# A change to a kernel

A Trainium2 kernel in Tile. Each change is traced through the code before it is run; then its result is given, and at the end why.

## The inputs

From the reference program:

~~~python
kernel_name = 'mk_adj_resnorm_d1_adj_256_054488'
def setup_inputs(seed: int = 0):
    np.random.seed(seed)
    _w = jnp.asarray
    def _rec_inputs():
        import jax
        import jax.numpy as jnp
        _gk = jax.random.key(seed)
        x = -7.109e-05 + 0.9999 * jax.random.normal(jax.random.fold_in(_gk, 1), (8, 2048, 256), jnp.float32)
        _a = jax.random.bernoulli(jax.random.fold_in(_gk, 2), 0.00390625, (2048, 2048))
        _a = jnp.logical_or(_a, jnp.swapaxes(_a, -1, -2))
        _a = jnp.logical_or(_a, jnp.eye(2048, dtype=bool))
        adj = _a.astype(jnp.int32)
        return x, adj
    x, adj = _rec_inputs()
    def _L0_gnn_setup():
        import jax, jax.numpy as jnp
        import numpy as np
        EPS = 1e-05
        def _layernorm(x, g, b):
            mu = jnp.mean(x, axis=-1, keepdims=True)
            var = jnp.mean(jnp.square(x - mu), axis=-1, keepdims=True)
            return (x - mu) * jax.lax.rsqrt(var + EPS) * g + b
        key = jax.random.key(seed)
        ks = jax.random.split(key, 8)
        F, N, C, H = (4096, 64, 256, 8)
        x = jax.random.normal(ks[0], (F, N, C), dtype=jnp.float32)
        adj = jax.random.randint(ks[1], (N, N), 0, 2, dtype=jnp.int32)
        adj = jnp.maximum(adj, jnp.eye(N, dtype=jnp.int32))
        s = 1.0 / np.sqrt(C)
        w_qkv = jax.random.normal(ks[2], (C, 3 * C), dtype=jnp.float32) * s
        w1 = jax.random.normal(ks[3], (C, C), dtype=jnp.float32) * s
        b1 = jnp.zeros((C,), dtype=jnp.float32)
        w2 = jax.random.normal(ks[4], (C, C), dtype=jnp.float32) * s
        b2 = jnp.zeros((C,), dtype=jnp.float32)
        ln1_g = jnp.ones((C,), jnp.float32)
        ln1_b = jnp.zeros((C,), jnp.float32)
        ln2_g = jnp.ones((C,), jnp.float32)
        ln2_b = jnp.zeros((C,), jnp.float32)
        return {'x': x, 'adj': adj, 'w_qkv': w_qkv, 'ln1_g': ln1_g, 'ln1_b': ln1_b, 'ln2_g': ln2_g, 'ln2_b': ln2_b, 'w1': w1, 'b1': b1, 'w2': w2, 'b2': b2}
    _L0_gnn_all = _L0_gnn_setup()
    _L0_gnn_in = {k: v for k, v in _L0_gnn_all.items() if k in ('w_qkv', 'ln1_g', 'ln1_b', 'ln2_g', 'ln2_b', 'w1', 'b1', 'w2', 'b2', )}
    del _L0_gnn_all
    return {
        "x": x,
        "adj": adj,
        "L0_gnn_w_qkv": _L0_gnn_in["w_qkv"],
        "L0_gnn_ln1_g": _L0_gnn_in["ln1_g"],
        "L0_gnn_ln1_b": _L0_gnn_in["ln1_b"],
        "L0_gnn_ln2_g": _L0_gnn_in["ln2_g"],
        "L0_gnn_ln2_b": _L0_gnn_in["ln2_b"],
        "L0_gnn_w1": _L0_gnn_in["w1"],
        "L0_gnn_b1": _L0_gnn_in["b1"],
        "L0_gnn_w2": _L0_gnn_in["w2"],
        "L0_gnn_b2": _L0_gnn_in["b2"],
    }
~~~

## The kernel

This version passes the check below.

~~~python
import math
from collections import deque
from contextlib import ExitStack
import concourse.bass as bass
import concourse.tile as tile
from concourse import mybir
from concourse._compat import with_exitstack
from concourse.masks import make_identity
F32 = mybir.dt.float32
BF16 = mybir.dt.bfloat16
I32 = mybir.dt.int32
F8 = mybir.dt.float8e5
AF = mybir.ActivationFunctionType
ALU = mybir.AluOpType
AX = mybir.AxisListType
P = 128
H = 8
D = 32
CH = 512
EPS = 1e-5
RS_MIN = 1e-19
RS_MAX = 1e25
MASKED = -57344.0
BIG = 2.0 ** 64
LOWEST = -3.0e38
def stats(nc, small, t, mhalf):
    st = small.tile([P, nc.vector.BN_STATS_DIM], F32, name="st")
    nc.vector.bn_stats(st, t)
    mv = small.tile([P, nc.vector.BN_AGGR_DIM], F32, name="mv")
    nc.vector.bn_aggr(mv, st)
    rs = small.tile([P, 1], F32, name="rs")
    nc.gpsimd.tensor_scalar(rs, mv[:, 1:2], EPS, 1.0, op0=ALU.add, op1=ALU.mult)
    nc.gpsimd.tensor_tensor(rs, rs, mhalf, ALU.pow)
    return mv, rs
def normalize(nc, dst, t, mv, rs):
    nc.vector.tensor_scalar(dst, t, mv[:, 0:1], rs, op0=ALU.subtract, op1=ALU.mult)
@with_exitstack
def fast_path(ctx, tc, cst, x, adj, out, RS):
    nc = tc.nc
    F, N, C = x.shape
    NT, NCK, TPC, MB = N // P, N // CH, CH // P, N // P
    mkp = ctx.enter_context(tc.tile_pool(name="mkp", bufs=1))
    ld = ctx.enter_context(tc.tile_pool(name="ld", bufs=5))
    kp = ctx.enter_context(tc.tile_pool(name="kp", bufs=NCK + 1))
    qp = ctx.enter_context(tc.tile_pool(name="qp", bufs=NCK + 1))
    vp = ctx.enter_context(tc.tile_pool(name="vp", bufs=NCK + 1))
    pp = ctx.enter_context(tc.tile_pool(name="pp", bufs=6))
    ap = ctx.enter_context(tc.tile_pool(name="ap", bufs=1))
    work = ctx.enter_context(tc.tile_pool(name="work", bufs=1))
    op = ctx.enter_context(tc.tile_pool(name="op", bufs=1))
    small = ctx.enter_context(tc.tile_pool(name="small", bufs=6))
    ps_s = ctx.enter_context(tc.tile_pool(name="ps_s", bufs=3, space=bass.MemoryType.PSUM))
    ps_o = ctx.enter_context(tc.tile_pool(name="ps_o", bufs=1, space=bass.MemoryType.PSUM))
    ps_d = ctx.enter_context(tc.tile_pool(name="ps_d", bufs=1, space=bass.MemoryType.PSUM))
    ctx.enter_context(tc.manual_schedule())
    ident, identb, wqkv, w1s, w2s = cst["ident"], cst["identb"], cst["wqkv"], cst["w1s"], cst["w2s"]
    def load_x(f, c):
        t = ld.tile([P, TPC, C], F32, name="in")
        nc.sync.dma_start(t, x[f, c * CH:(c + 1) * CH, :].rearrange("(j p) c -> p j c", p=P))
        return t
    mask = mkp.tile([P, MB, N], F8, name="mask")
    def turn_mask(qc, mc):
        cv = ld.tile([P, TPC, CH], BF16, name="in")
        for half in range(2):
            t = ld.tile([P, 2, CH], I32, name="in")
            q0 = qc * CH + half * 2 * P
            nc.sync.dma_start(t, adj[q0:q0 + 2 * P, mc * CH:(mc + 1) * CH].rearrange("(j p) m -> p j m", p=P))
            nc.vector.tensor_scalar(cv[:, 2 * half:2 * half + 2, :], t, 0.0, MASKED, op0=ALU.is_le, op1=ALU.mult)
        yield
        yield
        ps = ps_s.tile([P, TPC, CH], BF16, name="s")
        for r in range(TPC):
            for j in range(TPC):
                nc.tensor.transpose(ps[:, r, j * P:(j + 1) * P], cv[:, j, r * P:(r + 1) * P], identb)
        nc.scalar.copy(mask[:, mc * TPC:(mc + 1) * TPC, qc * CH:(qc + 1) * CH], ps, saturate=False)
        yield
    QT, KT, V = {}, {}, {}
    def project(f, c):
        xc = load_x(f, c)
        yield
        xT = work.tile([P, 2, CH], F32, name="turned")
        ps = ps_s.tile([P, 2, CH], F32, name="s")
        for a in range(2):
            for j in range(TPC):
                nc.tensor.transpose(ps[:, a, j * P:(j + 1) * P], xc[:, j, a * P:(a + 1) * P], ident)
        nc.scalar.copy(xT, ps)
        yield
        for store, pool, name, k0 in ((KT, kp, "kT", C), (QT, qp, "qT", 0)):
            ps = ps_s.tile([P, 2, CH], F32, name="s")
            for g in range(2):
                for a in range(2):
                    nc.tensor.matmul(ps[:, g, :], wqkv[:, a, k0 + g * P:k0 + (g + 1) * P], xT[:, a, :],
                                     start=(a == 0), stop=(a == 1))
            store[f, c] = pool.tile([P, 2, CH], F32, name=name)
            nc.scalar.copy(store[f, c], ps)
            yield
        ps = ps_s.tile([P, 2, CH], F32, name="s")
        psv = ps.rearrange("p a (b c) -> p (a b) c", c=C)
        for j in range(TPC):
            for a in range(2):
                nc.tensor.matmul(psv[:, j, :], xT[:, a, j * P:(j + 1) * P], wqkv[:, a, 2 * C:],
                                 start=(a == 0), stop=(a == 1))
        V[f, c] = vp.tile([P, TPC, C], F32, name="v")
        nc.scalar.copy(V[f, c], psv)
        yield
    PT, O, DEN, OT, DT, ACC = {}, {}, {}, {}, {}, {}
    def scores(item):
        f, qc, g, mb = item
        pt = PT[item] = pp.tile([P, 4, CH], F32, name="p")
        ps2 = [ps_s.tile([P, 2, CH], F32, name="s") for _ in range(2)]
        for half in (1, 0):
            for j in range(2):
                r = D * (2 * half + j)
                nc.tensor.matmul(ps2[half][:, j, :], KT[f, mb // TPC][r:r + D, g, (mb % TPC) * P:(mb % TPC + 1) * P],
                                 QT[f, qc][r:r + D, g, :], start=True, stop=True)
        for half, ps in enumerate(ps2):
            nc.vector.tensor_tensor(pt[:, 2 * half:2 * half + 2, :], ps,
                                    mask[:, mb, qc * CH:(qc + 1) * CH][:, None, :].to_broadcast([P, 2, CH]), ALU.add)
        nc.scalar.activation(pt, pt, AF.Exp, scale=1.0 / math.sqrt(D))
    POOLED = (0, 1, 4, 7, 10)
    MOVED = (2, 5, 8, 11)
    ALONE = [m for m in range(MB) if m not in POOLED + MOVED]
    LAST = MB - 1
    def values(item):
        f, qc, g, mb = item
        grp = (f, qc, g)
        if mb == 0:
            O[grp] = ps_o.tile([P, CH], F32, name="o")
            DEN[grp] = ps_d.tile([P, CH], F32, name="den")
        pt = PT[item]
        for h in range(4):
            r = D * h
            nc.tensor.matmul(O[grp][r:r + D, :], V[f, mb // TPC][:, mb % TPC, g * P + r:g * P + r + D], pt[:, h, :],
                             start=(mb == 0), stop=(mb == LAST))
        if mb == POOLED[1]:
            ACC[grp] = ap.tile([P, 4, CH], F32, name="acc")
            nc.gpsimd.tensor_tensor(ACC[grp], PT.pop((f, qc, g, POOLED[0])), PT.pop(item), ALU.add)
        elif mb in POOLED[2:]:
            nc.gpsimd.tensor_tensor(ACC[grp], ACC[grp], PT.pop(item), ALU.add)
        elif mb in MOVED[1:]:
            nc.gpsimd.dma_start(PT[f, qc, g, MOVED[0]], PT.pop(item), accum_op=ALU.add)
        terms = [PT.pop(item)] if mb in ALONE else []
        if mb == LAST:
            terms += [ACC.pop(grp), PT.pop((f, qc, g, MOVED[0]))]
        for n, term in enumerate(terms):
            for h in range(4):
                r = D * h
                nc.tensor.matmul(DEN[grp][r:r + D, :], cst["ones"], term[:, h, :],
                                 start=(mb == ALONE[0]), stop=(n == 2))
        if mb == LAST:
            OT[grp] = op.tile([P, CH], F32, name=f"oT{g}")
            nc.scalar.copy(OT[grp], O.pop(grp))
            DT[grp] = op.tile([P, CH], F32, name=f"dT{g}")
            nc.scalar.copy(DT[grp], DEN.pop(grp))
    def norm_stats(t):
        mv = small.tile([P, TPC, nc.vector.BN_AGGR_DIM], F32, name="mv")
        for j in range(TPC):
            st = small.tile([P, nc.vector.BN_STATS_DIM], F32, name="st")
            nc.vector.bn_stats(st, t[:, j, :])
            nc.vector.bn_aggr(mv[:, j, :], st)
        rs = small.tile([P, TPC], F32, name="rs")
        nc.gpsimd.tensor_scalar(rs, mv[:, :, 1], EPS, 1.0, op0=ALU.add, op1=ALU.mult)
        nc.gpsimd.tensor_tensor(rs, rs, cst["mhalf"], ALU.pow)
        return mv, rs
    def norm(t, mv, rs):
        nb = small.tile([P, TPC], F32, name="nb")
        nc.vector.scalar_tensor_tensor(nb, mv[:, :, 0], -1.0, rs, op0=ALU.mult, op1=ALU.mult)
        for j in range(TPC):
            nc.scalar.activation(t[:, j, :], t[:, j, :], AF.Identity, bias=nb[:, j:j + 1], scale=rs[:, j:j + 1])
    def rows(v):
        return v[:, None, :].to_broadcast([P, TPC, C])
    def tail(f, qc):
        xs = load_x(f, qc)
        rs_c = RS[:, f * NCK + qc, :].rearrange("p (j h) -> p j h", h=H)
        pd = ps_s.tile([P, 2, CH], F32, name="s")
        for g in range(2):
            dT = DT.pop((f, qc, g))
            for j in range(TPC):
                nc.tensor.transpose(pd[:, g, j * P:(j + 1) * P], dT[:, j * P:(j + 1) * P], ident)
        for g in range(2):
            nc.vector.reciprocal(rs_c[:, :, 4 * g:4 * g + 4], pd[:, g, :].rearrange("p (j c) -> p j c", c=P)[:, :, ::D])
        yield
        po = ps_s.tile([P, 2, CH], F32, name="s")
        pov = po.rearrange("p a (b c) -> p (a b) c", c=C)
        for g in range(2):
            oT = OT.pop((f, qc, g))
            for j in range(TPC):
                nc.tensor.transpose(pov[:, j, g * P:(g + 1) * P], oT[:, j * P:(j + 1) * P], ident)
        y = work.tile([P, TPC, C], F32, name="y")
        for j in range(TPC):
            nc.vector.tensor_tensor(y[:, j, :].rearrange("p (h d) -> p h d", d=D),
                                    pov[:, j, :].rearrange("p (h d) -> p h d", d=D),
                                    rs_c[:, j, :, None].to_broadcast([P, H, D]), ALU.mult)
        nc.gpsimd.tensor_tensor(y, y, xs, ALU.add)
        yield
        yield
        mv, rs = norm_stats(y)
        yield
        yield
        norm(y, mv, rs)
        yield
        py = ps_s.tile([P, 2, CH], F32, name="s")
        for a in range(2):
            for j in range(TPC):
                nc.tensor.transpose(py[:, a, j * P:(j + 1) * P], y[:, j, a * P:(a + 1) * P], ident)
        yT = work.tile([P, 2, CH], F32, name="turned")
        for a in range(2):
            nc.scalar.activation(yT[:, a, :], py[:, a, :], AF.Identity, bias=cst["be1c"][:, a:a + 1],
                                 scale=cst["g1c"][:, a:a + 1])
        nc.gpsimd.tensor_tensor(y, y, rows(cst["g1r"]), ALU.mult)
        nc.gpsimd.tensor_tensor(y, y, rows(cst["be1b2r"]), ALU.add)
        yield
        ph = ps_s.tile([P, 2, CH], F32, name="s")
        for d in range(2):
            for a in range(2):
                nc.tensor.matmul(ph[:, d, :], w1s[:, a, d * P:(d + 1) * P], yT[:, a, :], start=(a == 0), stop=(a == 1))
        hT = work.tile([P, 2, CH], F32, name="hT")
        for d in range(2):
            nc.scalar.activation(hT[:, d, :], ph[:, d, :], AF.Relu, bias=cst["b1s"][:, d:d + 1], scale=1.0)
        yield
        yield
        pf = ps_s.tile([P, 2, CH], F32, name="s")
        pfv = pf.rearrange("p a (b c) -> p (a b) c", c=C)
        for j in range(TPC):
            for d in range(2):
                nc.tensor.matmul(pfv[:, j, :], hT[:, d, j * P:(j + 1) * P], w2s[:, d, :], start=(d == 0), stop=(d == 1))
        z = y
        nc.vector.tensor_tensor(z, pfv, y, ALU.add)
        mv, rs = norm_stats(z)
        yield
        yield
        norm(z, mv, rs)
        nc.gpsimd.tensor_tensor(z, z, rows(cst["g2r"]), ALU.mult)
        nc.gpsimd.tensor_tensor(z, z, rows(cst["be2r"]), ALU.add)
        nc.gpsimd.tensor_tensor(z, z, xs, ALU.add)
        yield
        yield
        yield
        mv, rs = norm_stats(z)
        yield
        yield
        norm(z, mv, rs)
        nc.sync.dma_start(out[f, qc * CH:(qc + 1) * CH, :].rearrange("(j p) c -> p j c", p=P), z)
    fill = deque()
    def advance():
        while fill:
            if next(fill[0], fill) is not fill:
                return
            fill.popleft()
    def mask_ahead(qc):
        for mc in range(NCK):
            yield from turn_mask(qc, mc)
    items = [(f, qc, g, mb) for f in range(F) for qc in range(NCK) for g in range(2) for mb in range(MB)]
    LEAD = 2
    for c in range(NCK):
        for _ in project(0, c):
            pass
        for _ in turn_mask(0, c):
            pass
    for k in range(LEAD):
        scores(items[k])
    for t, item in enumerate(items):
        f, qc, g, mb = item
        if f == 0 and g == 0 and mb == 0 and qc + 1 < NCK:
            fill.append(mask_ahead(qc + 1))
        if f + 1 < F:
            if qc == NCK - 1 and g == 0 and mb == 0:
                fill.append(project(f + 1, 0))
            if qc == NCK - 1 and g == 1 and mb % TPC == 0 and mb:
                fill.append(project(f + 1, mb // TPC))
        if t + LEAD < len(items):
            nf, _, _, nmb = items[t + LEAD]
            while (nf, nmb // TPC) not in V:
                advance()
            scores(items[t + LEAD])
        values(item)
        if mb == MB - 1 and g == 1:
            fill.append(tail(f, qc))
        advance()
    while fill:
        advance()
@with_exitstack
def general_path(ctx, tc, cst, x, adj, out):
    nc = tc.nc
    F, N, C = x.shape
    NT, NCK, TPC = N // P, N // CH, CH // P
    keep = ctx.enter_context(tc.tile_pool(name="gkeep", bufs=1))
    wk = ctx.enter_context(tc.tile_pool(name="gwork", bufs=1))
    small = ctx.enter_context(tc.tile_pool(name="gsmall", bufs=2))
    psp = ctx.enter_context(tc.tile_pool(name="gps", bufs=2, space=bass.MemoryType.PSUM))
    ident = cst["ident"]
    wqkv, w1s, w2s = cst["wqkv"], cst["w1s"], cst["w2s"]
    qsel = keep.tile([P, 2], F32, name="qsel")
    for i in range(4):
        for par in range(2):
            nc.gpsimd.memset(qsel[i * D:(i + 1) * D, par:par + 1], 1.0 / math.sqrt(D) / BIG if i % 2 == par else 0.0)
    KT = keep.tile([P, 2, N], F32, name="gk")
    QT = keep.tile([P, 2, N], F32, name="gq")
    V = keep.tile([P, NT, C], F32, name="gv")
    with tc.For_i(0, F, 1) as f:
        for c in range(NCK):
            xc = wk.tile([P, TPC, C], F32, name="gx")
            nc.sync.dma_start(xc, x[bass.ds(f, 1), c * CH:(c + 1) * CH, :].rearrange("o (j p) c -> p (o j) c", p=P))
            xT = wk.tile([P, 2, CH], F32, name="gxT")
            ps = psp.tile([P, 2, CH], F32, name="g")
            for a in range(2):
                for j in range(TPC):
                    nc.tensor.transpose(ps[:, a, j * P:(j + 1) * P], xc[:, j, a * P:(a + 1) * P], ident)
            nc.scalar.copy(xT, ps)
            for dst, k0 in ((KT, C), (QT, 0)):
                ps = psp.tile([P, 2, CH], F32, name="g")
                for g in range(2):
                    for a in range(2):
                        nc.tensor.matmul(ps[:, g, :], wqkv[:, a, k0 + g * P:k0 + (g + 1) * P], xT[:, a, :],
                                         start=(a == 0), stop=(a == 1))
                nc.scalar.copy(dst[:, :, c * CH:(c + 1) * CH], ps)
            ps = psp.tile([P, 2, CH], F32, name="g")
            psv = ps.rearrange("p a (b c) -> p (a b) c", c=C)
            for j in range(TPC):
                for a in range(2):
                    nc.tensor.matmul(psv[:, j, :], xT[:, a, j * P:(j + 1) * P], wqkv[:, a, 2 * C:],
                                     start=(a == 0), stop=(a == 1))
            nc.scalar.copy(V[:, c * TPC:(c + 1) * TPC, :], psv)
        with tc.For_i(0, N, P) as n0:
            xs = wk.tile([P, C], F32, name="gxs")
            nc.sync.dma_start(xs, x[bass.ds(f, 1), bass.ds(n0, P), :].rearrange("o p c -> p (o c)"))
            ai = wk.tile([P, N], I32, name="gai")
            nc.sync.dma_start(ai, adj[bass.ds(n0, P), :])
            adjs = wk.tile([P, N], F32, name="gadj")
            nc.vector.tensor_scalar(adjs, ai, 0.0, -1.0, op0=ALU.is_le, op1=ALU.mult)
            q = wk.tile([P, 2, P], F32, name="gqn")
            nc.vector.tensor_copy(q, QT[:, :, bass.ds(n0, P)])
            qz = wk.tile([P, 2, 2, P], F32, name="gqz")
            for par in range(2):
                nc.vector.tensor_scalar(qz[:, :, par, :], q, qsel[:, par:par + 1], None, op0=ALU.mult)
            y = wk.tile([P, C], F32, name="gy")
            for h in range(H):
                g, i = divmod(h, 4)
                j, par = divmod(i, 2)
                sm = wk.tile([P, N], F32, name="gsm")
                mx = small.tile([P, NCK], F32, name="gmx")
                for mc in range(NCK):
                    ps = psp.tile([P, CH], F32, name="g")
                    nc.tensor.matmul(ps, qz[64 * j:64 * j + 64, g, par, :],
                                     KT[64 * j:64 * j + 64, g, mc * CH:(mc + 1) * CH], start=True, stop=True)
                    nc.vector.tensor_tensor_reduce(
                        out=sm[:, mc * CH:(mc + 1) * CH], in0=ps, in1=adjs[:, mc * CH:(mc + 1) * CH], scale=BIG,
                        scalar=LOWEST, op0=ALU.add, op1=ALU.max, accum_out=mx[:, mc:mc + 1])
                nb = small.tile([P, 1], F32, name="gnb")
                nc.vector.tensor_reduce(nb, mx, AX.X, ALU.max, negate=True)
                sums = small.tile([P, 1], F32, name="gsum")
                nc.scalar.activation(sm, sm, AF.Exp, bias=nb, scale=1.0, accum_out=sums)
                rsum = small.tile([P, 1], F32, name="grs")
                nc.vector.reciprocal(rsum, sums)
                o = psp.tile([P, D], F32, name="go")
                for mc in range(NCK):
                    pt = psp.tile([P, TPC, P], F32, name="g")
                    for r in range(TPC):
                        nc.tensor.transpose(pt[:, r, :], sm[:, mc * CH + r * P:mc * CH + (r + 1) * P], ident)
                    pts = wk.tile([P, TPC, P], F32, name="gpt")
                    nc.scalar.copy(pts, pt)
                    for r in range(TPC):
                        m = mc * TPC + r
                        nc.tensor.matmul(o, pts[:, r, :], V[:, m, h * D:(h + 1) * D], start=(m == 0), stop=(m == NT - 1))
                nc.vector.tensor_scalar(y[:, h * D:(h + 1) * D], o, rsum, None, op0=ALU.mult)
            nc.vector.tensor_tensor(y, y, xs, ALU.add)
            mv, rs = stats(nc, small, y, cst["mhalf"][:, 0:1])
            normalize(nc, y, y, mv, rs)
            nc.vector.tensor_tensor(y, y, cst["g1r"], ALU.mult)
            nc.vector.tensor_tensor(y, y, cst["be1r"], ALU.add)
            py = psp.tile([P, 2, P], F32, name="g")
            for a in range(2):
                nc.tensor.transpose(py[:, a, :], y[:, a * P:(a + 1) * P], ident)
            yT = wk.tile([P, 2, P], F32, name="gyT")
            nc.scalar.copy(yT, py)
            ph = psp.tile([P, 2, P], F32, name="g")
            for d in range(2):
                for a in range(2):
                    nc.tensor.matmul(ph[:, d, :], w1s[:, a, d * P:(d + 1) * P], yT[:, a, :], start=(a == 0), stop=(a == 1))
            hT = wk.tile([P, 2, P], F32, name="ghT")
            for d in range(2):
                nc.scalar.activation(hT[:, d, :], ph[:, d, :], AF.Relu, bias=cst["b1s"][:, d:d + 1], scale=1.0)
            pf = psp.tile([P, C], F32, name="g")
            for d in range(2):
                nc.tensor.matmul(pf, hT[:, d, :], w2s[:, d, :], start=(d == 0), stop=(d == 1))
            z = wk.tile([P, C], F32, name="gz")
            nc.vector.tensor_tensor(z, pf, y, ALU.add)
            nc.vector.tensor_tensor(z, z, cst["b2r"], ALU.add)
            mv, rs = stats(nc, small, z, cst["mhalf"][:, 0:1])
            normalize(nc, z, z, mv, rs)
            nc.vector.tensor_tensor(z, z, cst["g2r"], ALU.mult)
            nc.vector.tensor_tensor(z, z, cst["be2r"], ALU.add)
            nc.vector.tensor_tensor(z, z, xs, ALU.add)
            mv, rs = stats(nc, small, z, cst["mhalf"][:, 0:1])
            normalize(nc, z, z, mv, rs)
            nc.sync.dma_start(out[bass.ds(f, 1), bass.ds(n0, P), :].rearrange("o p c -> p (o c)"), z)
@with_exitstack
def kernel_body(
    ctx: ExitStack,
    tc: tile.TileContext,
    x: bass.AP,
    adj: bass.AP,
    w_qkv: bass.AP,
    ln1_g: bass.AP,
    ln1_b: bass.AP,
    ln2_g: bass.AP,
    ln2_b: bass.AP,
    w1: bass.AP,
    b1: bass.AP,
    w2: bass.AP,
    b2: bass.AP,
    out: bass.AP,
):
    nc = tc.nc
    F, N, C = x.shape
    assert C == H * D == 2 * P and N % CH == 0
    NCK, TPC = N // CH, CH // P
    const = ctx.enter_context(tc.tile_pool(name="const", bufs=1))
    cst = {}
    def weight(name, src):
        t = cst[name] = const.tile([P, 2, src.shape[1]], F32, name=name)
        nc.sync.dma_start(t, src.rearrange("(a p) k -> p a k", p=P))
    def row_of(pool, name, v):
        t = cst[name] = pool.tile([P, C], F32, name=name)
        nc.sync.dma_start(t, bass.AP(tensor=v.tensor, offset=v.offset, ap=[[0, P], [1, C]]))
    def cols_of(name, v):
        t = cst[name] = const.tile([P, 2], F32, name=name)
        nc.sync.dma_start(t, v.rearrange("(a p) -> p a", p=P))
    weight("wqkv", w_qkv)
    weight("w1s", w1)
    weight("w2s", w2)
    cols_of("b1s", b1)
    cols_of("g1c", ln1_g)
    cols_of("be1c", ln1_b)
    for name, v in (("g1r", ln1_g), ("g2r", ln2_g), ("be2r", ln2_b), ("be1b2r", ln1_b)):
        row_of(const, name, v)
    with tc.tile_pool(name="tmp", bufs=1) as tmp:
        row_of(tmp, "b2r", b2)
        nc.gpsimd.tensor_tensor(cst["be1b2r"], cst["be1b2r"], cst.pop("b2r"), ALU.add)
    cst["ident"] = const.tile([P, P], F32, name="ident")
    make_identity(nc, cst["ident"])
    cst["identb"] = const.tile([P, P], BF16, name="identb")
    nc.vector.tensor_copy(cst["identb"], cst["ident"])
    cst["ones"] = const.tile([P, D], F32, name="ones")
    nc.gpsimd.memset(cst["ones"], 1.0)
    cst["mhalf"] = const.tile([P, TPC], F32, name="mhalf")
    nc.gpsimd.memset(cst["mhalf"], -0.5)
    RS = const.tile([P, F * NCK, TPC * H], F32, name="RS")
    fast_path(tc, cst, x, adj, out, RS)
    with tc.tile_pool(name="gd", bufs=1) as gd, \
            tc.tile_pool(name="gdp", bufs=1, space=bass.MemoryType.PSUM) as gdp:
        ok = gd.tile([P, 2], F32, name="ok")
        nc.vector.tensor_reduce(ok[:, 0:1], RS.rearrange("p a b -> p (a b)"), AX.X, ALU.add)
        nc.vector.tensor_reduce(ok[:, 1:2], RS.rearrange("p a b -> p (a b)"), AX.X, ALU.min)
        nc.vector.tensor_scalar(ok[:, 0:1], ok[:, 0:1], RS_MAX, None, op0=ALU.is_le)
        nc.vector.tensor_scalar(ok[:, 1:2], ok[:, 1:2], RS_MIN, None, op0=ALU.is_ge)
        ps = gdp.tile([2, 1], F32, name="okp")
        nc.tensor.matmul(ps, ok, cst["ones"][:, 0:1], start=True, stop=True)
        n_ok = gd.tile([2, 1], F32, name="nok")
        nc.vector.tensor_copy(n_ok, ps)
        ps1 = gdp.tile([1, 1], F32, name="okq")
        nc.tensor.matmul(ps1, n_ok, cst["ones"][0:2, 0:1], start=True, stop=True)
        bad = gd.tile([1, 1], I32, name="bad")
        nc.vector.tensor_scalar(bad, ps1, 2.0 * P, None, op0=ALU.is_lt)
        flag = nc.values_load(bad[0:1, 0:1], min_val=0, max_val=1)
    with tc.If(flag > 0):
        with tc.tile_pool(name="grow", bufs=1) as grow:
            row_of(grow, "be1r", ln1_b)
            row_of(grow, "b2r", b2)
            general_path(tc, cst, x, adj, out)
_PRE = "L0_gnn_"
_INS = ["x", "adj"] + [_PRE + n for n in ("w_qkv", "ln1_g", "ln1_b", "ln2_g", "ln2_b", "w1", "b1", "w2", "b2")]
_OUTS = [((8, 2048, 256), "float32")]
def kernel(**inputs):
    import numpy as _np
    import concourse.bacc as _bacc
    import concourse.tile as _tile
    from concourse import mybir as _mybir
    from concourse.bass_utils import run_bass_kernel_spmd as _run
    nc = _bacc.Bacc("TRN2", target_bir_lowering=False, num_devices=1)
    arrays, args = {}, []
    for name in _INS:
        a = _np.ascontiguousarray(inputs[name])
        arrays[f"in_{name}_dram"] = a
        args.append(nc.dram_tensor(f"in_{name}_dram", a.shape, _mybir.dt.from_np(a.dtype), kind="ExternalInput").ap())
    for i, (shape, dtype) in enumerate(_OUTS):
        dt = _mybir.dt.from_np(_np.dtype(dtype))
        args.append(nc.dram_tensor(f"out_{i}_dram", shape, dt, kind="ExternalOutput").ap())
    with _tile.TileContext(nc) as tc:
        kernel_body(tc, *args)
    r = _run(nc, [arrays], core_ids=[0])
    return r.results[0]["out_0_dram"]
~~~

## The check

Each version is built for the chip and then run in the instruction-level simulator with its race detector on. The run must end, and the outputs must be finite and agree with the reference within bounds. A version can fail by a data race, a semaphore race, a deadlock, NaN or inf, wrong values, a read of memory that it has not written, or a refusal by the build. The simulator fills memory that was never written with NaN and refuses most reads of bytes that still belong to an earlier tile. Tile gives a tile its slot at its first write; tiles of one tag take their slots in the order in which the code first writes them, while other ready work may be reordered; a deadlock over slots is found when the kernel is built.

## Change 1, to the kernel above

~~~diff
--- before.py
+++ after.py
@@ -38,76 +38,107 @@
 def fast_path(ctx, tc, cst, x, adj, out, RS):
     nc = tc.nc
     F, N, C = x.shape
-    NT, NCK, TPC, MB = N // P, N // CH, CH // P, N // P
-    mkp = ctx.enter_context(tc.tile_pool(name="mkp", bufs=1))
-    ld = ctx.enter_context(tc.tile_pool(name="ld", bufs=5))
+    NCK, TPC, MB = N // CH, CH // P, N // P
+    dp = ctx.enter_context(tc.tile_pool(name="dp", bufs=1, space=bass.MemoryType.DRAM))
+    mkp = ctx.enter_context(tc.tile_pool(name="mkp", bufs=2))
+    ld = ctx.enter_context(tc.tile_pool(name="ld", bufs=3))
     kp = ctx.enter_context(tc.tile_pool(name="kp", bufs=NCK + 1))
     qp = ctx.enter_context(tc.tile_pool(name="qp", bufs=NCK + 1))
     vp = ctx.enter_context(tc.tile_pool(name="vp", bufs=NCK + 1))
-    pp = ctx.enter_context(tc.tile_pool(name="pp", bufs=6))
+    pp = ctx.enter_context(tc.tile_pool(name="pp", bufs=9))
     ap = ctx.enter_context(tc.tile_pool(name="ap", bufs=1))
     work = ctx.enter_context(tc.tile_pool(name="work", bufs=1))
     op = ctx.enter_context(tc.tile_pool(name="op", bufs=1))
-    small = ctx.enter_context(tc.tile_pool(name="small", bufs=6))
-    ps_s = ctx.enter_context(tc.tile_pool(name="ps_s", bufs=3, space=bass.MemoryType.PSUM))
-    ps_o = ctx.enter_context(tc.tile_pool(name="ps_o", bufs=1, space=bass.MemoryType.PSUM))
-    ps_d = ctx.enter_context(tc.tile_pool(name="ps_d", bufs=1, space=bass.MemoryType.PSUM))
+    small = ctx.enter_context(tc.tile_pool(name="small", bufs=4))
+    ps_s = [ctx.enter_context(tc.tile_pool(name=f"ps_s{i}", bufs=1, space=bass.MemoryType.PSUM)) for i in range(3)]
+    ps_x = [ctx.enter_context(tc.tile_pool(name=f"ps_x{i}", bufs=1, space=bass.MemoryType.PSUM)) for i in range(2)]
     ctx.enter_context(tc.manual_schedule())
     ident, identb, wqkv, w1s, w2s = cst["ident"], cst["identb"], cst["wqkv"], cst["w1s"], cst["w2s"]
-    def load_x(f, c):
-        t = ld.tile([P, TPC, C], F32, name="in")
-        nc.sync.dma_start(t, x[f, c * CH:(c + 1) * CH, :].rearrange("(j p) c -> p j c", p=P))
-        return t
-    mask = mkp.tile([P, MB, N], F8, name="mask")
+    state = {"pair": 0, "side": None, "turn": 0, "turned": False}
+    def score_pair():
+        i = state["pair"]
+        state["pair"] = (i + 1) % 3
+        return ps_s[i].tile([P, 2, CH], F32, name=f"s{i}")
+    def bank(dt=F32):
+        shape = [P, CH] if dt == F32 else [P, 2, CH]
+        if state["side"] is not None:
+            i = 1 - state["side"]
+            return ps_x[i].tile(shape, dt, name=f"x{i}")
+        i = state["turn"]
+        state["turn"] = (i + 1) % 5
+        pool = ps_s[i] if i < 3 else ps_x[i - 3]
+        return pool.tile(shape, dt, name=f"s{i}" if i < 3 else f"x{i - 3}")
+    MD = dp.tile([NCK, P, MB, CH], F8, name="md")
+    MK = {}
     def turn_mask(qc, mc):
+        if mc == 0:
+            MK[0, qc] = mkp.tile([P, MB, CH], F8, name="mask")
         cv = ld.tile([P, TPC, CH], BF16, name="in")
         for half in range(2):
             t = ld.tile([P, 2, CH], I32, name="in")
             q0 = qc * CH + half * 2 * P
             nc.sync.dma_start(t, adj[q0:q0 + 2 * P, mc * CH:(mc + 1) * CH].rearrange("(j p) m -> p j m", p=P))
             nc.vector.tensor_scalar(cv[:, 2 * half:2 * half + 2, :], t, 0.0, MASKED, op0=ALU.is_le, op1=ALU.mult)
-        yield
-        yield
-        ps = ps_s.tile([P, TPC, CH], BF16, name="s")
-        for r in range(TPC):
-            for j in range(TPC):
-                nc.tensor.transpose(ps[:, r, j * P:(j + 1) * P], cv[:, j, r * P:(r + 1) * P], identb)
-        nc.scalar.copy(mask[:, mc * TPC:(mc + 1) * TPC, qc * CH:(qc + 1) * CH], ps, saturate=False)
-        yield
+            yield 1
+        yield 1
+        for half in range(2):
+            ps = bank(BF16)
+            for r in range(2):
+                for j in range(TPC):
+                    rr = 2 * half + r
+                    nc.tensor.transpose(ps[:, r, j * P:(j + 1) * P], cv[:, j, rr * P:(rr + 1) * P], identb)
+            nc.scalar.copy(MK[0, qc][:, mc * TPC + 2 * half:mc * TPC + 2 * half + 2, :], ps, saturate=False)
+            yield 1
+        if mc == NCK - 1:
+            nc.sync.dma_start(MD[qc], MK[0, qc])
+    def load_mask(f, qc):
+        MK[f, qc] = mkp.tile([P, MB, CH], F8, name="mask")
+        nc.sync.dma_start(MK[f, qc], MD[qc])
     QT, KT, V = {}, {}, {}
     def project(f, c):
-        xc = load_x(f, c)
-        yield
+        xc = ld.tile([P, TPC, C], F32, name="in")
+        nc.sync.dma_start(xc, x[f, c * CH:(c + 1) * CH, :].rearrange("(j p) c -> p j c", p=P))
+        yield 3
+        while state["turned"]:
+            yield 1
+        state["turned"] = True
         xT = work.tile([P, 2, CH], F32, name="turned")
-        ps = ps_s.tile([P, 2, CH], F32, name="s")
         for a in range(2):
+            ps = bank()
             for j in range(TPC):
-                nc.tensor.transpose(ps[:, a, j * P:(j + 1) * P], xc[:, j, a * P:(a + 1) * P], ident)
-        nc.scalar.copy(xT, ps)
-        yield
+                nc.tensor.transpose(ps[:, j * P:(j + 1) * P], xc[:, j, a * P:(a + 1) * P], ident)
+            nc.scalar.copy(xT[:, a, :], ps)
+            yield 1
         for store, pool, name, k0 in ((KT, kp, "kT", C), (QT, qp, "qT", 0)):
-            ps = ps_s.tile([P, 2, CH], F32, name="s")
+            dst = pool.tile([P, 2, CH], F32, name=name)
             for g in range(2):
+                ps = bank()
                 for a in range(2):
-                    nc.tensor.matmul(ps[:, g, :], wqkv[:, a, k0 + g * P:k0 + (g + 1) * P], xT[:, a, :],
+                    nc.tensor.matmul(ps, wqkv[:, a, k0 + g * P:k0 + (g + 1) * P], xT[:, a, :],
                                      start=(a == 0), stop=(a == 1))
-            store[f, c] = pool.tile([P, 2, CH], F32, name=name)
-            nc.scalar.copy(store[f, c], ps)
-            yield
-        ps = ps_s.tile([P, 2, CH], F32, name="s")
-        psv = ps.rearrange("p a (b c) -> p (a b) c", c=C)
-        for j in range(TPC):
-            for a in range(2):
-                nc.tensor.matmul(psv[:, j, :], xT[:, a, j * P:(j + 1) * P], wqkv[:, a, 2 * C:],
-                                 start=(a == 0), stop=(a == 1))
-        V[f, c] = vp.tile([P, TPC, C], F32, name="v")
-        nc.scalar.copy(V[f, c], psv)
-        yield
-    PT, O, DEN, OT, DT, ACC = {}, {}, {}, {}, {}, {}
+                nc.scalar.copy(dst[:, g, :], ps)
+                if g == 0:
+                    yield 1
+            store[f, c] = dst
+            yield 1
+        dst = vp.tile([P, TPC, C], F32, name="v")
+        for jj in range(0, TPC, 2):
+            ps = bank()
+            for j in range(jj, jj + 2):
+                for a in range(2):
+                    nc.tensor.matmul(ps[:, (j - jj) * C:(j - jj + 1) * C], xT[:, a, j * P:(j + 1) * P],
+                                     wqkv[:, a, 2 * C:], start=(a == 0), stop=(a == 1))
+            nc.scalar.copy(dst[:, jj:jj + 2, :], ps.rearrange("p (b c) -> p b c", c=C))
+            if jj == 0:
+                yield 1
+        V[f, c] = dst
+        state["turned"] = False
+        yield 1
+    PT, O, OT, DT, ACC, RC = {}, {}, {}, {}, {}, {}
     def scores(item):
         f, qc, g, mb = item
         pt = PT[item] = pp.tile([P, 4, CH], F32, name="p")
-        ps2 = [ps_s.tile([P, 2, CH], F32, name="s") for _ in range(2)]
+        ps2 = [score_pair() for _ in range(2)]
         for half in (1, 0):
             for j in range(2):
                 r = D * (2 * half + j)
@@ -115,141 +146,152 @@
                                  QT[f, qc][r:r + D, g, :], start=True, stop=True)
         for half, ps in enumerate(ps2):
             nc.vector.tensor_tensor(pt[:, 2 * half:2 * half + 2, :], ps,
-                                    mask[:, mb, qc * CH:(qc + 1) * CH][:, None, :].to_broadcast([P, 2, CH]), ALU.add)
+                                    MK[f, qc][:, mb, None, :].to_broadcast([P, 2, CH]), ALU.add)
         nc.scalar.activation(pt, pt, AF.Exp, scale=1.0 / math.sqrt(D))
-    POOLED = (0, 1, 4, 7, 10)
-    MOVED = (2, 5, 8, 11)
-    ALONE = [m for m in range(MB) if m not in POOLED + MOVED]
     LAST = MB - 1
     def values(item):
         f, qc, g, mb = item
         grp = (f, qc, g)
         if mb == 0:
-            O[grp] = ps_o.tile([P, CH], F32, name="o")
-            DEN[grp] = ps_d.tile([P, CH], F32, name="den")
-        pt = PT[item]
+            i = state["side"]
+            O[grp] = ps_x[i].tile([P, CH], F32, name=f"x{i}")
         for h in range(4):
             r = D * h
-            nc.tensor.matmul(O[grp][r:r + D, :], V[f, mb // TPC][:, mb % TPC, g * P + r:g * P + r + D], pt[:, h, :],
+            nc.tensor.matmul(O[grp][r:r + D, :], V[f, mb // TPC][:, mb % TPC, g * P + r:g * P + r + D], PT[item][:, h, :],
                              start=(mb == 0), stop=(mb == LAST))
-        if mb == POOLED[1]:
-            ACC[grp] = ap.tile([P, 4, CH], F32, name="acc")
-            nc.gpsimd.tensor_tensor(ACC[grp], PT.pop((f, qc, g, POOLED[0])), PT.pop(item), ALU.add)
-        elif mb in POOLED[2:]:
-            nc.gpsimd.tensor_tensor(ACC[grp], ACC[grp], PT.pop(item), ALU.add)
-        elif mb in MOVED[1:]:
-            nc.gpsimd.dma_start(PT[f, qc, g, MOVED[0]], PT.pop(item), accum_op=ALU.add)
-        terms = [PT.pop(item)] if mb in ALONE else []
-        if mb == LAST:
-            terms += [ACC.pop(grp), PT.pop((f, qc, g, MOVED[0]))]
-        for n, term in enumerate(terms):
-            for h in range(4):
-                r = D * h
-                nc.tensor.matmul(DEN[grp][r:r + D, :], cst["ones"], term[:, h, :],
-                                 start=(mb == ALONE[0]), stop=(n == 2))
         if mb == LAST:
             OT[grp] = op.tile([P, CH], F32, name=f"oT{g}")
             nc.scalar.copy(OT[grp], O.pop(grp))
-            DT[grp] = op.tile([P, CH], F32, name=f"dT{g}")
-            nc.scalar.copy(DT[grp], DEN.pop(grp))
-    def norm_stats(t):
+    NPAIR = MB // 2 - 1
+    ISSUE, ADD, SUM = 2, 5, 20
+    def denominators(t):
+        def block(back):
+            return items[t - back] if 0 <= t - back < len(items) else (0, 0, 0, LAST)
+        item = block(ISSUE)
+        f, qc, g, mb = item
+        if mb % 2 == 0 and mb // 2 < NPAIR:
+            nc.gpsimd.dma_start(PT[f, qc, g, mb + 1], PT.pop(item), accum_op=ALU.add)
+        f, qc, g, mb = block(ADD)
+        grp, k = (f, qc, g), mb // 2
+        if mb % 2 == 0 and 0 < k < NPAIR:
+            pair = PT.pop((f, qc, g, mb + 1))
+            if k == 1:
+                ACC[grp] = ap.tile([P, 4, CH], F32, name="acc")
+                nc.gpsimd.tensor_tensor(ACC[grp], PT.pop((f, qc, g, 1)), pair, ALU.add)
+            else:
+                nc.gpsimd.tensor_tensor(ACC[grp], ACC[grp], pair, ALU.add)
+    def norm(t):
         mv = small.tile([P, TPC, nc.vector.BN_AGGR_DIM], F32, name="mv")
         for j in range(TPC):
             st = small.tile([P, nc.vector.BN_STATS_DIM], F32, name="st")
             nc.vector.bn_stats(st, t[:, j, :])
             nc.vector.bn_aggr(mv[:, j, :], st)
+        yield 1
         rs = small.tile([P, TPC], F32, name="rs")
         nc.gpsimd.tensor_scalar(rs, mv[:, :, 1], EPS, 1.0, op0=ALU.add, op1=ALU.mult)
         nc.gpsimd.tensor_tensor(rs, rs, cst["mhalf"], ALU.pow)
-        return mv, rs
-    def norm(t, mv, rs):
+        yield 2
         nb = small.tile([P, TPC], F32, name="nb")
         nc.vector.scalar_tensor_tensor(nb, mv[:, :, 0], -1.0, rs, op0=ALU.mult, op1=ALU.mult)
         for j in range(TPC):
             nc.scalar.activation(t[:, j, :], t[:, j, :], AF.Identity, bias=nb[:, j:j + 1], scale=rs[:, j:j + 1])
+        yield 1
     def rows(v):
         return v[:, None, :].to_broadcast([P, TPC, C])
-    def tail(f, qc):
-        xs = load_x(f, qc)
-        rs_c = RS[:, f * NCK + qc, :].rearrange("p (j h) -> p j h", h=H)
-        pd = ps_s.tile([P, 2, CH], F32, name="s")
-        for g in range(2):
-            dT = DT.pop((f, qc, g))
+    def tail(f, qc, g):
+        grp = (f, qc, g)
+        terms = [PT.pop((f, qc, g, LAST - 1)), PT.pop((f, qc, g, LAST)), ACC.pop(grp)]
+        ps = bank()
+        for n, term in enumerate(terms):
+            for h in range(4):
+                r = D * h
+                nc.tensor.matmul(ps[r:r + D, :], cst["ones"], term[:, h, :], start=(n == 0), stop=(n == 2))
+        dT = op.tile([P, CH], F32, name="dT")
+        nc.scalar.copy(dT, ps)
+        yield 1
+        ps = bank()
+        for j in range(TPC):
+            nc.tensor.transpose(ps[:, j * P:(j + 1) * P], dT[:, j * P:(j + 1) * P], ident)
+        if g == 0:
+            RC[f, qc] = op.tile([P, TPC, H], F32, name="rc")
+        rc = RC[f, qc]
+        nc.vector.reciprocal(rc[:, :, 4 * g:4 * g + 4], ps.rearrange("p (j c) -> p j c", c=P)[:, :, ::D])
+        if g == 0:
+            return
+        rcf = rc.rearrange("p j h -> p (j h)")
+        nc.vector.tensor_tensor(RS[:, 0, :], RS[:, 0, :], rcf, ALU.add)
+        nc.vector.tensor_tensor(RS[:, 1, :], RS[:, 1, :], rcf, ALU.min)
+        yield 1
+        xin = x[f, qc * CH:(qc + 1) * CH, :].rearrange("(j p) c -> p j c", p=P)
+        y = work.tile([P, TPC, C], F32, name="y")
+        for gg in range(2):
+            oT = OT.pop((f, qc, gg))
+            ps = bank()
             for j in range(TPC):
-                nc.tensor.transpose(pd[:, g, j * P:(j + 1) * P], dT[:, j * P:(j + 1) * P], ident)
-        for g in range(2):
-            nc.vector.reciprocal(rs_c[:, :, 4 * g:4 * g + 4], pd[:, g, :].rearrange("p (j c) -> p j c", c=P)[:, :, ::D])
-        yield
-        po = ps_s.tile([P, 2, CH], F32, name="s")
-        pov = po.rearrange("p a (b c) -> p (a b) c", c=C)
-        for g in range(2):
-            oT = OT.pop((f, qc, g))
-            for j in range(TPC):
-                nc.tensor.transpose(pov[:, j, g * P:(g + 1) * P], oT[:, j * P:(j + 1) * P], ident)
-        y = work.tile([P, TPC, C], F32, name="y")
-        for j in range(TPC):
-            nc.vector.tensor_tensor(y[:, j, :].rearrange("p (h d) -> p h d", d=D),
-                                    pov[:, j, :].rearrange("p (h d) -> p h d", d=D),
-                                    rs_c[:, j, :, None].to_broadcast([P, H, D]), ALU.mult)
-        nc.gpsimd.tensor_tensor(y, y, xs, ALU.add)
-        yield
-        yield
-        mv, rs = norm_stats(y)
-        yield
-        yield
-        norm(y, mv, rs)
-        yield
-        py = ps_s.tile([P, 2, CH], F32, name="s")
-        for a in range(2):
-            for j in range(TPC):
-                nc.tensor.transpose(py[:, a, j * P:(j + 1) * P], y[:, j, a * P:(a + 1) * P], ident)
+                nc.tensor.transpose(ps[:, j * P:(j + 1) * P], oT[:, j * P:(j + 1) * P], ident)
+            nc.vector.tensor_tensor(y[:, :, gg * P:(gg + 1) * P].rearrange("p j (h d) -> p j h d", d=D),
+                                    ps.rearrange("p (j h d) -> p j h d", h=4, d=D),
+                                    rc[:, :, 4 * gg:4 * gg + 4, None].to_broadcast([P, TPC, 4, D]), ALU.mult)
+            yield 1
+        RC.pop((f, qc))
+        nc.gpsimd.dma_start(y, xin, accum_op=ALU.add)
+        yield 3
+        yield from norm(y)
+        while state["turned"]:
+            yield 1
+        state["turned"] = True
         yT = work.tile([P, 2, CH], F32, name="turned")
         for a in range(2):
-            nc.scalar.activation(yT[:, a, :], py[:, a, :], AF.Identity, bias=cst["be1c"][:, a:a + 1],
-                                 scale=cst["g1c"][:, a:a + 1])
+            ps = bank()
+            for j in range(TPC):
+                nc.tensor.transpose(ps[:, j * P:(j + 1) * P], y[:, j, a * P:(a + 1) * P], ident)
+            nc.scalar.activation(yT[:, a, :], ps, AF.Identity, bias=cst["be1c"][:, a:a + 1], scale=cst["g1c"][:, a:a + 1])
+            yield 1
         nc.gpsimd.tensor_tensor(y, y, rows(cst["g1r"]), ALU.mult)
         nc.gpsimd.tensor_tensor(y, y, rows(cst["be1b2r"]), ALU.add)
-        yield
-        ph = ps_s.tile([P, 2, CH], F32, name="s")
-        for d in range(2):
-            for a in range(2):
-                nc.tensor.matmul(ph[:, d, :], w1s[:, a, d * P:(d + 1) * P], yT[:, a, :], start=(a == 0), stop=(a == 1))
         hT = work.tile([P, 2, CH], F32, name="hT")
         for d in range(2):
-            nc.scalar.activation(hT[:, d, :], ph[:, d, :], AF.Relu, bias=cst["b1s"][:, d:d + 1], scale=1.0)
-        yield
-        yield
-        pf = ps_s.tile([P, 2, CH], F32, name="s")
-        pfv = pf.rearrange("p a (b c) -> p (a b) c", c=C)
-        for j in range(TPC):
-            for d in range(2):
-                nc.tensor.matmul(pfv[:, j, :], hT[:, d, j * P:(j + 1) * P], w2s[:, d, :], start=(d == 0), stop=(d == 1))
+            ps = bank()
+            for a in range(2):
+                nc.tensor.matmul(ps, w1s[:, a, d * P:(d + 1) * P], yT[:, a, :], start=(a == 0), stop=(a == 1))
+            nc.scalar.activation(hT[:, d, :], ps, AF.Relu, bias=cst["b1s"][:, d:d + 1], scale=1.0)
+            yield 1
+        state["turned"] = False
         z = y
-        nc.vector.tensor_tensor(z, pfv, y, ALU.add)
-        mv, rs = norm_stats(z)
-        yield
-        yield
-        norm(z, mv, rs)
+        for jj in range(0, TPC, 2):
+            ps = bank()
+            for j in range(jj, jj + 2):
+                for d in range(2):
+                    nc.tensor.matmul(ps[:, (j - jj) * C:(j - jj + 1) * C], hT[:, d, j * P:(j + 1) * P], w2s[:, d, :],
+                                     start=(d == 0), stop=(d == 1))
+            nc.vector.tensor_tensor(z[:, jj:jj + 2, :], ps.rearrange("p (b c) -> p b c", c=C), z[:, jj:jj + 2, :], ALU.add)
+            yield 1
+        yield from norm(z)
         nc.gpsimd.tensor_tensor(z, z, rows(cst["g2r"]), ALU.mult)
         nc.gpsimd.tensor_tensor(z, z, rows(cst["be2r"]), ALU.add)
-        nc.gpsimd.tensor_tensor(z, z, xs, ALU.add)
-        yield
-        yield
-        yield
-        mv, rs = norm_stats(z)
-        yield
-        yield
-        norm(z, mv, rs)
+        nc.gpsimd.dma_start(z, xin, accum_op=ALU.add)
+        yield 5
+        yield from norm(z)
         nc.sync.dma_start(out[f, qc * CH:(qc + 1) * CH, :].rearrange("(j p) c -> p j c", p=P), z)
-    fill = deque()
-    def advance():
-        while fill:
-            if next(fill[0], fill) is not fill:
-                return
-            fill.popleft()
+    fill = []
+    def start(t, gen):
+        fill.append([t, gen])
+    def run(e, t):
+        wait = next(e[1], None)
+        if wait is None:
+            fill.remove(e)
+        else:
+            e[0] = t + wait
+    def advance(t):
+        for e in fill:
+            if e[0] <= t:
+                return run(e, t)
     def mask_ahead(qc):
         for mc in range(NCK):
             yield from turn_mask(qc, mc)
+    def projections(f, c0, c1):
+        for c in range(c0, c1):
+            yield from project(f, c)
     items = [(f, qc, g, mb) for f in range(F) for qc in range(NCK) for g in range(2) for mb in range(MB)]
     LEAD = 2
     for c in range(NCK):
@@ -257,28 +299,41 @@
             pass
         for _ in turn_mask(0, c):
             pass
+    state["side"] = 0
     for k in range(LEAD):
         scores(items[k])
-    for t, item in enumerate(items):
-        f, qc, g, mb = item
+    for t, (f, qc, g, mb) in enumerate(items):
+        if mb == 0 and t:
+            state["side"] = 1 - state["side"]
         if f == 0 and g == 0 and mb == 0 and qc + 1 < NCK:
-            fill.append(mask_ahead(qc + 1))
-        if f + 1 < F:
-            if qc == NCK - 1 and g == 0 and mb == 0:
-                fill.append(project(f + 1, 0))
-            if qc == NCK - 1 and g == 1 and mb % TPC == 0 and mb:
-                fill.append(project(f + 1, mb // TPC))
+            start(t, mask_ahead(qc + 1))
+        if g == 1 and mb == 0 and (f or qc == NCK - 1) and (f + 1 < F or qc + 1 < NCK):
+            load_mask(f + (qc + 1) // NCK, (qc + 1) % NCK)
+        if f + 1 < F and qc == NCK - 1:
+            if g == 0 and mb == 0:
+                start(t, projections(f + 1, 0, 1))
+            if g == 1 and mb % TPC == 0 and mb:
+                start(t, projections(f + 1, mb // TPC, mb // TPC + 1))
+        if mb:
+            advance(t)
+            if mb % 2:
+                advance(t)
         if t + LEAD < len(items):
             nf, _, _, nmb = items[t + LEAD]
             while (nf, nmb // TPC) not in V:
-                advance()
+                for e in list(fill):
+                    run(e, t)
             scores(items[t + LEAD])
-        values(item)
-        if mb == MB - 1 and g == 1:
-            fill.append(tail(f, qc))
-        advance()
+        values(items[t])
+        denominators(t)
+        if mb == LAST:
+            start(t + SUM - MB + 1, tail(f, qc, g))
+    t = len(items)
+    for i in range(ADD):
+        denominators(t + i)
     while fill:
-        advance()
+        t += 1
+        advance(t)
 @with_exitstack
 def general_path(ctx, tc, cst, x, adj, out):
     nc = tc.nc
@@ -445,13 +500,15 @@
     nc.gpsimd.memset(cst["ones"], 1.0)
     cst["mhalf"] = const.tile([P, TPC], F32, name="mhalf")
     nc.gpsimd.memset(cst["mhalf"], -0.5)
-    RS = const.tile([P, F * NCK, TPC * H], F32, name="RS")
+    RS = const.tile([P, 2, TPC * H], F32, name="RS")
+    nc.gpsimd.memset(RS[:, 0, :], 0.0)
+    nc.gpsimd.memset(RS[:, 1, :], 1.0)
     fast_path(tc, cst, x, adj, out, RS)
     with tc.tile_pool(name="gd", bufs=1) as gd, \
             tc.tile_pool(name="gdp", bufs=1, space=bass.MemoryType.PSUM) as gdp:
         ok = gd.tile([P, 2], F32, name="ok")
-        nc.vector.tensor_reduce(ok[:, 0:1], RS.rearrange("p a b -> p (a b)"), AX.X, ALU.add)
-        nc.vector.tensor_reduce(ok[:, 1:2], RS.rearrange("p a b -> p (a b)"), AX.X, ALU.min)
+        nc.vector.tensor_reduce(ok[:, 0:1], RS[:, 0, :], AX.X, ALU.add)
+        nc.vector.tensor_reduce(ok[:, 1:2], RS[:, 1, :], AX.X, ALU.min)
         nc.vector.tensor_scalar(ok[:, 0:1], ok[:, 0:1], RS_MAX, None, op0=ALU.is_le)
         nc.vector.tensor_scalar(ok[:, 1:2], ok[:, 1:2], RS_MIN, None, op0=ALU.is_ge)
         ps = gdp.tile([2, 1], F32, name="okp")
~~~

### Trace

1. The diff, in order.
- Pools: a DRAM pool `dp`; `mkp` 2 slots of [P,16,512] fp8; `ld` 5 to 3; `pp` 6 to 9; `ap` stays at 1; `small` 4; PSUM becomes `ps_s0..2` and `ps_x0..1`.
- `score_pair`/`bank` rotate the PSUM tiles. `turn_mask` stores to `MD`, and `load_mask` reads it back.
- `project` works bank by bank under `state["turned"]`.
- `scores` reads `MK[f, qc]`. `values` keeps only O. `denominators` does accumulate DMAs and `ACC`.
- `tail` runs per g: it sums the denominators, fills `rc` and updates `RS`, and adds x by DMA.
- `fill` becomes a list of timed entries. `advance(t)` runs the first due entry: once for mb > 0, twice for odd mb.
- `RS` shrinks to [P,2,32] and is memset to 0 and 1.

2. SBUF bytes per partition: constants 15616, mkp 16384, ld 12288, kp+qp+vp 61440, pp 73728, ap 8192, work 12288, op 6272, small 512. The sum is 206720 against about 208 KiB, so it fits with about 6,100 spare.

3. PSUM. The three `s{i}` tags take two banks each and the `x{i}` tags one each, which makes 8. A bf16 [P,2,512] tile is 2 KiB, one bank. In V the two j groups share a bank, but each closes before the next `start`. The Trainium skill's PSUM page says `first_mm` clears bits, not data, so the finished half survives.

4. Mask. Does `MK[0, qc]` get written before `scores` reads it? `turn_mask` yields 5 times per mc, so all copies are out after 20 runs. For qc=1 the entry runs at t=1..15 and 17..21, well before t=30. `MD[qc]` is stored at the end of each mask, and its first reload is at f=0, qc=3, g=1. Both go through tracked tiles, so the write is ordered before the read.

5. `RS`. Both rows are memset before the first add and min. Sum against RS_MAX and minimum against RS_MIN keep the meaning of the check; starting the minimum at 1.0 cannot hide a value below 1e-19. This closes.

6. Accumulate DMAs. `PT[mb+1] += PT[mb]` is issued at t=mb+2. The O matmul reading `PT[mb+1]` was emitted at t=mb+1, and the add at t=mb+5 comes later. Both overlaps go through tracked tiles, and the DMA is on gpsimd, where the skill's DMA page puts accumulation. No fault here.

7. `pp` slots. Do 9 cover the live tiles? At group-relative t=7, when tile 9 is allocated, tiles 8, 7, 6, 5, 3 and 1 are live, plus the new one: 7. If the previous group's tiles 14 and 15 are still held, that makes 9. Exactly full, but not over, provided the adds proceed.

8. `ACC` has one slot. The new one is first written in `denominators` when `k == 1`, at relative t = 2 + ADD = 7. The old one is last read in the first run of the previous group's `tail`, due at t+5 after LAST, relative 4. Is that run always emitted by relative 7? This depends on `advance`, which gives priority to older entries.

9. First group change. `mask_ahead(1)` is ahead of tail(0,0,0), which is due at 20. At t=20 (even) the mask takes the only turn. At t=21 (mb=5, two turns) both run. The new ACC comes at t=16+7=23, so this one is in time.

10. Second group change. Tail(0,0,1) is due at 36. The list is [tail(0,0,1), mask_ahead(2)], and at t=36 the tail is first. The new ACC comes at t=39. In time.

11. Third group change, by hand. Tail(0,0,1) runs:
- 36 dT, 37 reciprocal and RS, 38 and 39 the y halves, 40 the x DMA (`yield 3`);
- 43 stats, 44 rs (`yield 2`), 46 normalize, 47 yT a=0;
- t=48 has mb=0 and no turn; 49 yT a=1, 50 and 51 hT, 52 and 53 z;
- 54 stats, 55 rs, 57 normalize, 58 the x DMA (`yield 5`).

`mask_ahead(2)` gets only the turns left over: 33, 34, 35, 37, 39, 41, 42, 43, 45, 47, 49, 51, 53, 55, and so on. That is 14 runs by t=55, so with 20 needed it is still live.

12. Tail(0,1,0) is appended at t=47, due 52, third in the list. t=52: one turn, to tail(0,0,1). t=53: two turns, tail(0,0,1) and the mask. t=54: one turn, tail(0,0,1). t=55: two turns, tail(0,0,1) and the mask. 56 goes to the mask, 57 to both older entries, 58 to tail(0,0,1). At t=59 the older tail waits until 63, the mask takes the first turn, and tail(0,1,0) gets the second. So `ACC.pop(grp)` for (0,1,0) happens at t=59.

13. At t=55 `block(ADD)` is items[50] = (0,1,1,2), with k=1. `ap.tile(...)` for (0,1,1) is written there by `nc.gpsimd.tensor_tensor`. The one `acc` slot belongs to (0,1,0), whose last readers, the `cst["ones"]` matmuls, are emitted four steps later.

14. Can the readers overtake? Under `manual_schedule` the code order stands on each engine. Even with each engine running ahead on its own, gpsimd stops at this add, and with it the later accumulate DMAs. Tiles 46 and 47 and relative 1, 3, 5, 6, 7, 8 and 9 hold all nine `pp` slots (the DMA freeing 6 follows the blocked add only at t=56). `scores` at t=56 needs a tenth. The scores matmuls of later steps stand in front of the tail's matmuls on TensorE, and their PSUM pairs drain only through the Vector add into that missing tile. The cycle closes: acc slot, tail matmul, scores, `pp` slot, gpsimd.

15. Remaining places. `turned`: the prologue exhausts each `project`, which resets the flag. During the wait loop for V every entry is run, so the flag's holder progresses. `rc`: (0,0,1) finished with it at t=39, before the write for (0,1,0). `oT0`: read at 38, rewritten at 47. `y`: a single slot, used only by the g=1 tails, and tail(0,0,1) ends about t=68, before the next.

16. Weighing. Space, operands, mask and checks close. The `acc` slot does not: the schedule of generator turns is fixed Python, so the late tail at t=59 against the write at t=55 holds on every run. The forecast is a slot deadlock found at build time, the writer of the second group's `acc` in qc=1 waiting for a read that comes later in the program.

Verdict before the run: it deadlocks (chance of passing: 8 in 100).

### Result

The version deadlocked.

~~~text
DeadlockException: Deadlock detected!
Tile acc_1617 (needed by I-1618, InstTensorTensor from kernel.py::180) is waiting for a slot of tag 'acc' (without tag= or offset=, a tile's tag is its name) of pool 'ap' (bufs=1); all of that tag's slots are held by acc_1257.
Tile p_1629 (needed by I-1636, InstTensorTensor from kernel.py::148) is waiting for a slot of tag 'p' (without tag= or offset=, a tile's tag is its name) of pool 'pp' (bufs=9); all of that tag's slots are held by p_1343, p_1368, p_1421, p_1463, p_1507, p_1527, p_1548, p_1575, p_1603.
Tile s2_1656 (needed by I-1657, InstMatmult from kernel.py::145) is waiting for a slot of tag 's2' (without tag= or offset=, a tile's tag is its name) of pool 'ps_s2' (bufs=1); all of that tag's slots are held by s2_1630.
If the tiles on a line above must be live at the same time, raise bufs= for their tag or give some of them another tag.
  line 546, in kernel: with _tile.TileContext(nc) as tc:
~~~

## Trying a fix

Step 13 found this fault: `acc_1617`, wanted by I-1618, is the `acc` tile of (0,1,1), and `acc_1257` that of (0,1,0). The lines for `p_1629` and `s2_1656` are step 14's cycle. The read of `ACC` needs a fixed place before its next write, outside the shared turns.

~~~diff
--- before.py
+++ after.py
@@ -181,4 +181,13 @@
             else:
                 nc.gpsimd.tensor_tensor(ACC[grp], ACC[grp], pair, ALU.add)
+        if mb == LAST and t >= ADD:
+            terms = [PT.pop((f, qc, g, LAST - 1)), PT.pop((f, qc, g, LAST)), ACC.pop(grp)]
+            ps = bank()
+            for n, term in enumerate(terms):
+                for h in range(4):
+                    r = D * h
+                    nc.tensor.matmul(ps[r:r + D, :], cst["ones"], term[:, h, :], start=(n == 0), stop=(n == 2))
+            DT[grp] = op.tile([P, CH], F32, name="dT")
+            nc.scalar.copy(DT[grp], ps)
     def norm(t):
         mv = small.tile([P, TPC, nc.vector.BN_AGGR_DIM], F32, name="mv")
@@ -201,13 +210,7 @@
     def tail(f, qc, g):
         grp = (f, qc, g)
-        terms = [PT.pop((f, qc, g, LAST - 1)), PT.pop((f, qc, g, LAST)), ACC.pop(grp)]
-        ps = bank()
-        for n, term in enumerate(terms):
-            for h in range(4):
-                r = D * h
-                nc.tensor.matmul(ps[r:r + D, :], cst["ones"], term[:, h, :], start=(n == 0), stop=(n == 2))
-        dT = op.tile([P, CH], F32, name="dT")
-        nc.scalar.copy(dT, ps)
-        yield 1
+        while grp not in DT:
+            yield 1
+        dT = DT.pop(grp)
         ps = bank()
         for j in range(TPC):
@@ -328,5 +331,5 @@
         denominators(t)
         if mb == LAST:
-            start(t + SUM - MB + 1, tail(f, qc, g))
+            start(t + SUM - MB + 2, tail(f, qc, g))
     t = len(items)
     for i in range(ADD):
~~~

The denominator matmuls now come at relative step 4 of the next group, always before the `acc` write at 7; pool sizes stay. The new risk is the single `dT`, rewritten every 16 steps. Counted by hand, (0,1,0) reads it at t=59, before t=68, and `y` is stored at t=68, before its rewrite at t=70. The wait on `DT` covers the loop for `V` at t=130. A fault hidden behind the deadlock remains possible. Chance of passing: 83 in 100.

The patched version passed the check.

The run confirms that the order closes the deadlock and that no second fault showed; the patched version was not run on a chip. The patch cures the fault: the sums keep their form and `bufs=1` stays. It gives up the free placing of these matmuls among the queue's turns. A second `acc` slot would need 8192 bytes against about 6,100 spare. The wait on `DT` and the later due time were not tested alone.

## Why change 1 failed

The rule comes from the message: the next tile of a tag needs a released slot, so with one slot the last read of a tile must be able to run before the next tile's first write. A read that stands later in the code is no deadlock by itself; here it stood on TensorE behind `scores` matmuls, and these waited, through their PSUM pairs, for `pp` slots that only the blocked write, work behind it, or the tail's own matmuls could free. `advance` serves the oldest due entry first and gives no such order. The earlier kernel also had `bufs=1` for `acc`, but `values` popped `ACC` at `mb == LAST`, before the next group's first write.

On a chip. The build stops while the instructions are being ordered, so no program exists and nothing reaches a chip.

The trace in hindsight. The forecast was right. Steps 11 to 14 decided it, and they hold. The message settles step 14's open point, whether the reads could overtake: the three tiles wait as the chain predicts. Step 15's claim on `y` was counted only for `tail(0,0,1)`. Later tails were not counted there; the patched version has no guard on `y`, and its run showed no fault in it.

To carry over. When the last read of a tile moves into a deferred work queue, count the queue's turns by hand until several entries are live together, and compare the step of that read with the first write of the tile that needs its slot, which for one slot is the next tile of the tag. Where the read comes later, ask whether the work in front of it can finish while that write is blocked.
